# DLRM tower: field embeddings, pairwise bilinear interactions and a top MLP

A Trainium2 kernel in raw Bass, and a series of changes to it. Each change is traced through the code, then its result is given.

The kernel fetches 39 embeddings for 512 samples: four blocks of small tables by one-hot matmuls on the tensor engine, which rebuild each fp32 word from a bf16 upper half and a 16-bit lower half, and six blocks by indirect DMAs from `pool` followed by transposes. ACT copies every block into `eT`; each `quad` step then multiplies weights by `eT` into PSUM banks 0 to 5, VectorE multiplies the result by the partner block into `prod`, and `sel` matmuls sum it into `z_ps`. The z blocks, with dense rows written in by DMA, feed `w1_sb`, all but the last in early rounds through `side_ps`, and two more layers give `y`. ACT, VectorE, the tensor engine and `sp` walk the one list `PLAN` and take their own steps from it; semaphores such as `eT_made`, `ids_half_made`, `hot_used` and `multiplied` order them.

## The inputs

The reference program's inputs, by name, type and shape:

~~~text
dense_ctx: float32 [512, 16]
ids: int32 [512, 39]
tbl_0: float32 [12500, 32]
tbl_1: float32 [125000, 32]
tbl_2: float32 [1000, 32]
tbl_3: float32 [12500, 32]
tbl_4: float32 [12500, 32]
tbl_5: float32 [125000, 32]
tbl_6: float32 [1000, 32]
tbl_7: float32 [1250, 32]
tbl_8: float32 [125000, 32]
tbl_9: float32 [1000, 32]
tbl_10: float32 [1250, 32]
tbl_11: float32 [125000, 32]
tbl_12: float32 [12500, 32]
tbl_13: float32 [125000, 32]
tbl_14: float32 [12500, 32]
tbl_15: float32 [1000, 32]
tbl_16: float32 [1250, 32]
tbl_17: float32 [125000, 32]
tbl_18: float32 [1000, 32]
tbl_19: float32 [12500, 32]
tbl_20: float32 [1250, 32]
tbl_21: float32 [12500, 32]
tbl_22: float32 [1250, 32]
tbl_23: float32 [1000, 32]
tbl_24: float32 [1000, 32]
tbl_25: float32 [1000, 32]
tbl_26: float32 [12500, 32]
tbl_27: float32 [1000, 32]
tbl_28: float32 [12500, 32]
tbl_29: float32 [12500, 32]
tbl_30: float32 [1000, 32]
tbl_31: float32 [1000, 32]
tbl_32: float32 [12500, 32]
tbl_33: float32 [1250, 32]
tbl_34: float32 [1250, 32]
tbl_35: float32 [12500, 32]
tbl_36: float32 [12500, 32]
tbl_37: float32 [1000, 32]
tbl_38: float32 [12500, 32]
W_top1: float32 [757, 512]
b_top1: float32 [512]
W_top2: float32 [512, 256]
b_top2: float32 [256]
W_top3: float32 [256, 1]
L0_rec_w: float32 [32, 741, 32]
~~~

## The kernel

This version passes the check below.

~~~python
from contextlib import ExitStack
import numpy as np
import concourse.bass as bass
from concourse import mybir
ALU = mybir.AluOpType
ACT = mybir.ActivationFunctionType
BF16 = mybir.dt.bfloat16
F16 = mybir.dt.float16
F32 = mybir.dt.float32
I32 = mybir.dt.int32
U16 = mybir.dt.uint16
U8 = mybir.dt.uint8
P = 128
F = 39
K = 32
B = 512
NCHUNK = B // P
G = P // K
NBLK = -(-F // G)
NDENSE = 16
H1, H2 = 512, 256
M1, M2 = H1 // P, H2 // P
TABLE_ROWS = [12500, 125000, 1000, 12500, 12500, 125000, 1000, 1250, 125000, 1000, 1250, 125000, 12500,
              125000, 12500, 1000, 1250, 125000, 1000, 12500, 1250, 12500, 1250, 1000, 1000, 1000, 12500,
              1000, 12500, 12500, 1000, 1000, 12500, 1250, 1250, 12500, 12500, 1000, 12500]
HP = 125
LOOKED = [0, 1, 2, 4]
GATHERED = [J for J in range(NBLK) if J not in LOOKED]
NHOT = len(LOOKED)
SMALL = [f for f in range(F) if TABLE_ROWS[f] == 1000] + [f for f in range(F) if TABLE_ROWS[f] == 1250]
HOT_FIELDS = [SMALL[G * h:G * h + G] for h in range(NHOT)]
NSLICE = [TABLE_ROWS[fields[0]] // HP for fields in HOT_FIELDS]
assert all(TABLE_ROWS[f] == HP * n for fields, n in zip(HOT_FIELDS, NSLICE) for f in fields)
SLICE_BASE = [sum(NSLICE[:h]) for h in range(NHOT)]
ROW_SETS = sorted(set(NSLICE))
HOT_BUFS = 6
_rest = [f for f in range(F) if not any(f in fields for fields in HOT_FIELDS)]
BLOCKS = []
for _J in range(NBLK):
    if _J in LOOKED:
        BLOCKS.append(HOT_FIELDS[LOOKED.index(_J)])
    else:
        BLOCKS.append(_rest[:G])
        _rest = _rest[G:]
assert not _rest
FIELDS_IN = [len(fields) for fields in BLOCKS]
DIAGONAL = [[(2, 0), (0, 1), (1, 2), (1, 3)], [(3, 0), (3, 2)]]
DIAGONAL_PARTS = [[(0, 1, 2), (1, 2, G), (2, 0, 1)], [(3, 0, G)]]
QUADS = []
for _J in range(NBLK):
    QUADS += [(_J, _I, FIELDS_IN[_J]) for _I in range(_J)]
    QUADS.append((_J, _J, 2 if FIELDS_IN[_J] == G else 1))
NQUAD = len(QUADS)
TILE_BASE = [sum(n for _, _, n in QUADS[:q]) for q in range(NQUAD + 1)]
NTILE = TILE_BASE[-1]
FIRST_QUAD = [min(q for q in range(NQUAD) if QUADS[q][0] == J) for J in range(NBLK)]
LAST_QUAD = [max(q for q in range(NQUAD) if QUADS[q][0] == J) for J in range(NBLK)]
W_BASE = [sum(J + 1 for J in range(_J)) for _J in range(NBLK + 1)]
WTILES = W_BASE[NBLK]
PAIRS = [(q, i, min(2, QUADS[q][2] - i)) for q in range(NQUAD) for i in range(0, QUADS[q][2], 2)]
NPAIR = len(PAIRS)
PAIR_OF_TILE = [p for p, (_, _, n) in enumerate(PAIRS) for _ in range(n)]
FIRST_TILE = [TILE_BASE[q] + i for q, i, _ in PAIRS]
PAIRS_THROUGH = [sum(1 for p in PAIRS if p[0] <= q) for q in range(NQUAD)]
TSLOTS = 3
XSLOTS = 6
ZTILES = P // G
ZM = ZTILES // G
NZ = -(-NTILE // ZTILES)
ROUNDS = [[0, 1], [2, 3], [4]]
SEL_LAG = 2
KEEP_LEAD = 3
PACE = 2
Z_LAG = 2
def sources(q):
    J, I, n = QUADS[q]
    if I < J:
        return [[(r, c) for c in range(G)] for r in range(n)]
    if FIELDS_IN[J] == G:
        return DIAGONAL
    return [[pair for pair in DIAGONAL[0] if pair[1] < FIELDS_IN[J]]]
def w_tile(q):
    J, I, _ = QUADS[q]
    return W_BASE[J] + I
def pair_of(a, b):
    i, j = min(a, b), max(a, b)
    return i * (2 * F - i - 1) // 2 + (j - i - 1)
def z_row(t, r):
    return (t // ZTILES) * P + (t % G) * K + (t % ZTILES // G) * G + r
_taken = {(TILE_BASE[q] + i, c) for q in range(NQUAD) for i, tile in enumerate(sources(q)) for _, c in tile}
_free = [[z_row(t, c) for c in range(G) if (t, c) not in _taken] for t in range(NTILE)]
DENSE_ROWS = [(rows[0], rows[1] - rows[0]) for rows in _free if len(rows) == 2][:NDENSE // 2]
assert len(DENSE_ROWS) == NDENSE // 2
DENSE_BLOCKS = sorted({first // P for first, _ in DENSE_ROWS})
def plan():
    steps, done = [], 0
    early = [(m, n) for n in range(len(ROUNDS)) for m in range(M1)]
    since = 0
    def sums(upto, exact):
        nonlocal done
        end = TILE_BASE[upto + 1] if upto >= 0 else 0
        while done < end and (exact or end - done >= G - done % G):
            n = min(G - done % G, end - done)
            steps.append(("sums", done, n))
            done += n
            if done % ZTILES == 0 or done == NTILE:
                steps.append(("z", (done - 1) // ZTILES, sum(s[0] == "sums" for s in steps)))
    def there(zb):
        names = [s[:2] for s in steps]
        return ("z", zb) in names and sum(s[0] == "quad" for s in names[names.index(("z", zb)):]) > Z_LAG
    steps += [("ids", 0), ("lower", 0), ("look", 0, 0, 8), ("ids", 1), ("lower", 1), ("look", 1, 0, 8),
              ("ids", 2), ("keep", 0), ("lower", 2), ("look", 2, 0, 8), ("ids", 3), ("keep", 1), ("lower", 3),
              ("quad", 0), ("look", 3, 0, 2), ("keep", 2), ("quad", 1), ("look", 3, 2, 5), ("quad", 2),
              ("look", 3, 5, 8), ("quad", 3), ("look", 3, 8, 10), ("keep", 4), ("keep", 3)]
    sums(1, True)
    for q in range(4, NQUAD):
        J = QUADS[q][0]
        steps.append(("quad", q))
        since += 1
        for T in GATHERED[1:]:
            if q == FIRST_QUAD[T] - KEEP_LEAD:
                steps.append(("keep", T))
        near = any(0 < FIRST_QUAD[T] - KEEP_LEAD - q <= 1 for T in GATHERED)
        if early and since >= PACE and not near and all(there(zb) for zb in ROUNDS[early[0][1]]):
            steps.append(("early", *early.pop(0)))
            since = 0
        sums(q - SEL_LAG, False)
        sums(q - SEL_LAG - 1, True)
    sums(NQUAD - 2, True)
    steps += [("early", *e) for e in early]
    sums(NQUAD - 1, True)
    return steps
PLAN = plan()
TURNS = [s[1] for s in PLAN if s[0] == "keep"]
SUMS = [s for s in PLAN if s[0] == "sums"]
EARLY = [s[1:] for s in PLAN if s[0] == "early"]
SUMS_THROUGH = [next(i + 1 for i, s in enumerate(SUMS) if s[1] + s[2] >= FIRST_TILE[p] + PAIRS[p][2])
                for p in range(NPAIR)]
assert sorted(TURNS) == list(range(NBLK))
assert [T for T in TURNS if T in LOOKED] == LOOKED and [T for T in TURNS if T in GATHERED] == GATHERED
def turns(J):
    return TURNS.index(J) + 1
def lay_out_weights(w, W_top1):
    wst = np.zeros((G, K, WTILES, G, K), w.dtype)
    w1 = np.zeros((NZ * P, H1), W_top1.dtype)
    for q, (J, I, n) in enumerate(QUADS):
        for i, tile in enumerate(sources(q)):
            for src, c in tile:
                a, b = BLOCKS[J][src], BLOCKS[I][c]
                block = w[:, pair_of(a, b), :]
                wst[src, :, w_tile(q), c, :] = block if a > b else block.T
                w1[z_row(TILE_BASE[q] + i, c)] = W_top1[pair_of(a, b)]
    for i, (first, step) in enumerate(DENSE_ROWS):
        w1[first:first + step + 1:step] = W_top1[F * (F - 1) // 2 + 2 * i:][:2]
    return wst.reshape(P, WTILES * P), w1
def dlrm_tower(nc, tables, hot_tables, ids, hot_ids, dense_t, wst, w1, w2, columns, y):
    with ExitStack() as ctx:
        def sb(name, shape, dt=F32):
            return ctx.enter_context(nc.sbuf_tensor(name, shape, dt))
        def sem(name):
            return ctx.enter_context(nc.semaphore(name))
        ids_sb = sb("ids_sb", [P, NCHUNK * F], I32)
        ident = sb("ident", [P, P])
        sel = sb("sel", [P, ZM, K])
        gathered = {J: sb(f"gathered{J}", [P, NCHUNK, P]) for J in GATHERED}
        eT = sb("eT", [P, NBLK, B])
        w_sb = sb("w_sb", [P, WTILES, P])
        prod = sb("prod", [P, XSLOTS, 2, B])
        row_int = {n: sb(f"row_int{n}", [P, n], I32) for n in ROW_SETS}
        row_of = {n: sb(f"row_of{n}", [P, n]) for n in ROW_SETS}
        hot_ids_sb = sb("hot_ids_sb", [NHOT * G, B], I32)
        ids16 = sb("ids16", [NHOT * G, B], F16)
        spread = sb("spread", [NHOT * G, NHOT * G, HP], F16)
        ids_half = [sb(f"ids_half{h}", [P, G, B], F16) for h in range(NHOT)]
        tabs = sb("tabs", [P, G * K * sum(NSLICE)])
        tab = [tabs[:, G * K * SLICE_BASE[h]:G * K * (SLICE_BASE[h] + NSLICE[h])].rearrange("p (f c) -> p f c", f=G)
               for h in range(NHOT)]
        upper = [tab[h].bitcast(BF16) for h in range(NHOT)]
        bytes_of = [tab[h].bitcast(U8) for h in range(NHOT)]
        lower = [[sb(f"lower{i}_{h}", [P, G, NSLICE[h] * K], BF16) for h in range(NHOT)] for i in range(2)]
        hot = [sb(f"hot{i}", [P, G, B], BF16) for i in range(HOT_BUFS)]
        columns_sb = sb("columns_sb", [P, M1 + 2 * M2])
        b1_sb = columns_sb[:, 0:M1]
        b2_sb = columns_sb[:, M1:M1 + M2]
        w3_sb = columns_sb[:, M1 + M2:]
        w1_sb = sb("w1_sb", [P, NZ, H1])
        w2_sb = sb("w2_sb", [P, M1, H2])
        z_sb = sb("z_sb", [P, NZ, B])
        h_early = [tabs[:, M1 * B * i:M1 * B * (i + 1)].rearrange("p (m b) -> p m b", m=M1) for i in range(2)]
        h1_sum = [prod[:, m // 2, m % 2, :] for m in range(M1)]
        h1_sb = [prod[:, 2 + m // 2, m % 2, :] for m in range(M1)]
        h2_sb = [prod[:, 4, m, :] for m in range(M2)]
        y_sb = prod[0:1, 5, 0, :]
        ps = ctx.enter_context(nc.psum_tensor("ps", [P, 8, B], F32))
        z_ps, side_ps = ps[:, 6, :], ps[:, 7, :]
        look_ps = [[ps[:, bank, :] for bank in banks] for banks in [(4, 5), (6, 7), (4, 5), (6, 7)]]
        h1_ps = [ps[:, bank, :] for bank in (1, 5, 2, 3)]
        h2_ps = [ps[:, bank, :] for bank in (0, 4)]
        y_ps = z_ps[0:1, :]
        ids_in = sem("ids_in")
        hot_ids_in = sem("hot_ids_in")
        tab_in = [sem(f"tab_in{h}") for h in range(NHOT)]
        w_in = [sem(f"w_in{J}") for J in range(NBLK)]
        mlp_in = sem("mlp_in")
        consts_zero = sem("consts_zero")
        consts_made = sem("consts_made")
        pad_zeroed = sem("pad_zeroed")
        rows_numbered = sem("rows_numbered")
        rows_made = sem("rows_made")
        ids16_made = sem("ids16_made")
        spread_made = sem("spread_made")
        ids_spread = sem("ids_spread")
        ids_half_made = sem("ids_half_made")
        lower_made = sem("lower_made")
        hot_made = sem("hot_made")
        hot_used = sem("hot_used")
        rows_in = {J: sem(f"rows_in{J}") for J in GATHERED}
        turned = sem("turned")
        eT_made = sem("eT_made")
        t_made = sem("t_made")
        multiplied = sem("multiplied")
        summed = sem("summed")
        z_kept = sem("z_kept")
        dense_in = {zb: sem(f"dense_in{zb}") for zb in DENSE_BLOCKS}
        early_made = sem("early_made")
        early_kept = sem("early_kept")
        early_added = sem("early_added")
        h1_made = sem("h1_made")
        h1_added = sem("h1_added")
        h1_kept = sem("h1_kept")
        h2_made = sem("h2_made")
        h2_kept = sem("h2_kept")
        y_made = sem("y_made")
        y_kept = sem("y_kept")
        y_out = sem("y_out")
        mlp_loads = [(w1_sb[:, :, :], w1.rearrange("(k p) n -> p k n", p=P)),
                     (w2_sb[:, :, :], w2.rearrange("(k p) n -> p k n", p=P)),
                     (columns_sb[:, :], columns)]
        tab_pieces = [(0, 112), (112, HP)]
        hot_block = [(h, c) for h in range(NHOT) for c in range(NSLICE[h])]
        def wait_z(engine, zb):
            engine.wait_ge(z_kept, zb + 1)
            if zb in DENSE_BLOCKS:
                engine.wait_ge(dense_in[zb], 16 * sum(first // P == zb for first, _ in DENSE_ROWS))
        block = ctx.enter_context(nc.Block())
        @block.sync
        def _(sp):
            def load_table(h):
                for a, b in tab_pieces:
                    sp.dma_start(tab[h][a:b, :, :].rearrange("p f c -> p (f c)"),
                                 hot_tables[h][a:b, :]).then_inc(tab_in[h], 16)
            def load_w(J):
                a, b = W_BASE[J], W_BASE[J + 1]
                sp.dma_start(w_sb[:, a:b, :].rearrange("p t c -> p (t c)"),
                             wst[:, P * a:P * b]).then_inc(w_in[J], 16)
            sp.dma_start(ids_sb[:, :], ids).then_inc(ids_in, 16)
            sp.dma_start(hot_ids_sb[:, :], hot_ids).then_inc(hot_ids_in, 16)
            load_table(0)
            load_table(1)
            load_table(2)
            for J in range(3):
                load_w(J)
            load_table(3)
            for J in range(3, NBLK):
                load_w(J)
            for dst, src in mlp_loads:
                sp.dma_start(dst, src).then_inc(mlp_in, 16)
            for step in PLAN:
                if step[0] == "z" and step[1] in DENSE_BLOCKS:
                    sp.wait_ge(z_kept, step[1] + 1)
                    for i, (first, row_step) in enumerate(DENSE_ROWS):
                        if first // P == step[1]:
                            p = first % P
                            sp.dma_start(z_sb[p:p + row_step + 1:row_step, step[1], :],
                                         dense_t[2 * i:2 * i + 2, :]).then_inc(dense_in[step[1]], 16)
            sp.wait_ge(y_kept, 1)
            sp.dma_start(y.rearrange("b o -> o b"), y_sb).then_inc(y_out, 16)
            sp.wait_ge(y_out, 16)
        @block.gpsimd
        def _(pool):
            pool.memset(ident[:, :], 0.0).then_inc(consts_zero, 1)
            pool.memset(sel[:, :, :], 1.0).then_inc(consts_zero, 1)
            for n in ROW_SETS:
                pool.iota(row_int[n][:, :], pattern=[[1, n]], base=0, channel_multiplier=n).then_inc(rows_numbered, 1)
            pool.wait_ge(consts_zero, 2)
            pool.affine_select(out=ident[:, :], in_=ident[:, :], compare_op=ALU.not_equal, fill=1.0, base=0,
                               pattern=[[-1, P]], channel_multiplier=1).then_inc(consts_made, 1)
            pool.affine_select(out=sel[:, :, :], in_=sel[:, :, :], compare_op=ALU.is_ge, fill=0.0, base=0,
                               pattern=[[P, ZM], [-K, K]], channel_multiplier=1).then_inc(consts_made, 1)
            pool.wait_ge(consts_made, 2)
            pool.affine_select(out=sel[:, :, :], in_=sel[:, :, :], compare_op=ALU.is_ge, fill=0.0, base=K - 1,
                               pattern=[[-P, ZM], [K, K]], channel_multiplier=-1).then_inc(consts_made, 1)
            pool.wait_ge(ids_in, 16)
            fields = [(J, r) for J in GATHERED for r in range(FIELDS_IN[J])]
            for J, r in fields:
                f = BLOCKS[J][r]
                for b in range(NCHUNK):
                    pool.indirect_dma_start(
                        gathered[J][:, b, K * r:K * r + K], None, tables[f],
                        bass.IndirectOffsetOnAxis(ap=ids_sb[:, F * b + f:F * b + f + 1], axis=0),
                    ).then_inc(rows_in[J], 16)
            for i, (m, n) in enumerate(EARLY):
                if n > 0:
                    pool.wait_ge(early_kept, i + 1)
                    if n > 1:
                        pool.wait_ge(early_added, i - 2 * M1 + 1)
                    pool.tensor_tensor(h_early[0][:, m, :], h_early[0][:, m, :], h_early[1][:, m, :],
                                       ALU.add).then_inc(early_added, 1)
        @block.scalar
        def _(act):
            act.wait_ge(hot_ids_in, 16)
            act.activation(ids16[:, :], hot_ids_sb[:, :], ACT.Copy).then_inc(ids16_made, 1)
            act.wait_ge(rows_numbered, len(ROW_SETS))
            for n in ROW_SETS:
                act.activation(row_of[n][:, :], row_int[n][:, :], ACT.Copy).then_inc(rows_made, 1)
            for step in PLAN:
                if step[0] == "ids":
                    h = step[1]
                    act.wait_ge(ids_spread, h + 1)
                    act.activation(ids_half[h][0:HP, :, :], ps[0:HP, 0:G, :], ACT.Copy).then_inc(ids_half_made, 1)
                elif step[0] == "lower":
                    h = step[1]
                    act.wait_ge(tab_in[h], 16 * len(tab_pieces))
                    for i in range(2):
                        act.activation(lower[i][h][0:HP, :, :], bytes_of[h][0:HP, :, 1 - i::4], ACT.Copy,
                                       scale=256.0 if i == 0 else 1.0).then_inc(lower_made, 1)
                elif step[0] == "keep":
                    J = step[1]
                    n = K * FIELDS_IN[J]
                    if J in LOOKED:
                        h = LOOKED.index(J)
                        act.wait_ge(hot_used, SLICE_BASE[h] + NSLICE[h])
                        words = eT[:, J, :]
                        act.activation(words.bitcast(BF16)[:, 1::2], look_ps[h][0], ACT.Copy)
                        act.activation(words.bitcast(U16)[:, 0::2], look_ps[h][1], ACT.Copy).then_inc(eT_made, 1)
                    else:
                        act.wait_ge(turned, GATHERED.index(J) + 1)
                        act.activation(eT[0:n, J, :], side_ps[0:n, :], ACT.Copy).then_inc(eT_made, 1)
                elif step[0] == "z":
                    act.wait_ge(summed, step[2])
                    act.activation(z_sb[:, step[1], :], z_ps, ACT.Copy).then_inc(z_kept, 1)
                elif step[0] == "early":
                    m, n = step[1:]
                    i = EARLY.index((m, n))
                    act.wait_ge(early_made, i + 1)
                    if n == 0:
                        act.wait_ge(mlp_in, 16 * len(mlp_loads))
                        act.wait_ge(lower_made, 2 * NHOT)
                        act.wait_ge(hot_used, len(hot_block))
                        act.activation(h_early[0][:, m, :], side_ps, ACT.Identity,
                                       bias=b1_sb[:, m:m + 1]).then_inc(early_kept, 1)
                    else:
                        if n > 1:
                            act.wait_ge(early_added, i - 2 * M1 + 1)
                        act.activation(h_early[1][:, m, :], side_ps, ACT.Copy).then_inc(early_kept, 1)
            for m in range(M1):
                act.wait_ge(h1_added, m + 1)
                act.activation(h1_sb[m], h1_sum[m], ACT.Relu).then_inc(h1_kept, 1)
            for m in range(M2):
                act.wait_ge(h2_made, m + 1)
                act.activation(h2_sb[m], h2_ps[m], ACT.Relu, bias=b2_sb[:, m:m + 1]).then_inc(h2_kept, 1)
            act.wait_ge(y_made, 1)
            act.activation(y_sb, y_ps, ACT.Copy).then_inc(y_kept, 1)
        @block.vector
        def _(dve):
            n = K * FIELDS_IN[NBLK - 1]
            dve.memset(eT[n:P, NBLK - 1, :], 0.0).then_inc(pad_zeroed, 1)
            dve.wait_ge(consts_made, 3)
            dve.tensor_copy(spread[:, :, :], ident[0:NHOT * G, 0:NHOT * G].rearrange("p (f o) -> p f o", o=1)
                            .broadcast_to([NHOT * G, NHOT * G, HP])).then_inc(spread_made, 1)
            for step in PLAN:
                if step[0] == "look":
                    h, c0, c1 = step[1:]
                    if c0 == 0:
                        dve.wait_ge(rows_made, len(ROW_SETS))
                        dve.wait_ge(ids_half_made, h + 1)
                    for c in range(c0, c1):
                        n = SLICE_BASE[h] + c
                        if n >= HOT_BUFS:
                            dve.wait_ge(hot_used, n - HOT_BUFS + 1)
                        dve.tensor_scalar(hot[n % HOT_BUFS][0:HP, :, :], ids_half[h][0:HP, :, :],
                                          row_of[NSLICE[h]][0:HP, c:c + 1], None, ALU.is_equal).then_inc(hot_made, 1)
                elif step[0] == "quad":
                    q = step[1]
                    J, I, _ = QUADS[q]
                    for p in range(NPAIR):
                        if PAIRS[p][0] != q:
                            continue
                        n = PAIRS[p][2]
                        dve.wait_ge(t_made, p + 1)
                        if q == FIRST_QUAD[J]:
                            dve.wait_ge(eT_made, turns(J))
                        if p >= XSLOTS:
                            dve.wait_ge(summed, SUMS_THROUGH[p - XSLOTS])
                        s = 2 * (p % TSLOTS)
                        dve.tensor_tensor(prod[:, p % XSLOTS, 0:n, :], ps[:, s:s + n, :],
                                          eT[:, I:I + 1, :].broadcast_to([P, n, B]), ALU.mult).then_inc(multiplied, 1)
            for m in range(M1):
                dve.wait_ge(h1_made, m + 1)
                if m == 0:
                    dve.wait_ge(early_kept, len(EARLY))
                    dve.wait_ge(early_added, M1 * (len(ROUNDS) - 1))
                    dve.wait_ge(summed, len(SUMS))
                dve.tensor_tensor(h1_sum[m], h1_ps[m], h_early[0][:, m, :], ALU.add).then_inc(h1_added, 1)
        @block.tensor
        def _(pe):
            side_used = [(eT_made, turns(LOOKED[-1]))]
            def side_free():
                while side_used:
                    pe.wait_ge(*side_used.pop())
            pe.wait_ge(consts_made, 3)
            pe.wait_ge(ids16_made, 1)
            pe.wait_ge(spread_made, 1)
            for step in PLAN:
                if step[0] == "ids":
                    h = step[1]
                    if h > 0:
                        pe.wait_ge(ids_half_made, h)
                    for r in range(G):
                        mm = pe.matmul(ps[0:HP, r, :], spread[:, G * h + r, :], ids16[:, :], start=True, stop=True)
                    mm.then_inc(ids_spread, 1)
                elif step[0] == "look":
                    h, c0, c1 = step[1:]
                    if c0 == 0:
                        pe.wait_ge(tab_in[h], 16 * len(tab_pieces))
                        pe.wait_ge(lower_made, 2 * (h + 1))
                        if h >= 2:
                            pe.wait_ge(eT_made, turns(LOOKED[h - 2]))
                    for c in range(c0, c1):
                        n = SLICE_BASE[h] + c
                        pe.wait_ge(hot_made, n + 1)
                        first, last = c == 0, c == NSLICE[h] - 1
                        for r in range(G):
                            pe.matmul(look_ps[h][0][K * r:K * r + K, :],
                                      upper[h][0:HP, r, 2 * K * c + 1:2 * K * c + 2 * K:2],
                                      hot[n % HOT_BUFS][0:HP, r, :], start=first, stop=last)
                        for i in range(2):
                            for r in range(G):
                                mm = pe.matmul(look_ps[h][1][K * r:K * r + K, :],
                                               lower[i][h][0:HP, r, K * c:K * c + K],
                                               hot[n % HOT_BUFS][0:HP, r, :],
                                               start=(first and i == 0), stop=(last and i == 1))
                        mm.then_inc(hot_used, 1)
                elif step[0] == "keep" and step[1] in GATHERED:
                    J = step[1]
                    n = K * FIELDS_IN[J]
                    pe.wait_ge(rows_in[J], 16 * FIELDS_IN[J] * NCHUNK)
                    side_free()
                    for b in range(NCHUNK):
                        mm = pe.transpose(side_ps[0:n, P * b:P * b + P], gathered[J][:, b, 0:n], ident[:, :])
                    mm.then_inc(turned, 1)
                    side_used.append((eT_made, turns(J)))
                elif step[0] == "quad":
                    q = step[1]
                    J, I, nt = QUADS[q]
                    if q == FIRST_QUAD[J]:
                        pe.wait_ge(eT_made, turns(J))
                        pe.wait_ge(w_in[J], 16)
                        if J == NBLK - 1:
                            pe.wait_ge(pad_zeroed, 1)
                    if q == 0:
                        pe.wait_ge(ids_half_made, NHOT)
                    if q == 1:
                        pe.wait_ge(eT_made, turns(2))
                    for p in range(NPAIR):
                        if PAIRS[p][0] != q:
                            continue
                        _, first, n = PAIRS[p]
                        if p >= TSLOTS:
                            pe.wait_ge(multiplied, p - TSLOTS + 1)
                        for i in range(first, first + n):
                            for src, c0, c1 in DIAGONAL_PARTS[i] if I == J else [(i, 0, G)]:
                                rows, cols = slice(K * src, K * src + K), slice(K * c0, K * c1)
                                mm = pe.matmul(ps[cols, 2 * (p % TSLOTS) + i - first, :], w_sb[rows, w_tile(q), cols],
                                               eT[rows, J, :], start=True, stop=True)
                        mm.then_inc(t_made, 1)
                elif step[0] == "sums":
                    for t in range(step[1], step[1] + step[2]):
                        p = PAIR_OF_TILE[t]
                        u = t % ZTILES
                        if t == step[1] or p != PAIR_OF_TILE[t - 1]:
                            pe.wait_ge(multiplied, p + 1)
                        if t == 0:
                            pe.wait_ge(eT_made, turns(4))
                        elif u == 0:
                            pe.wait_ge(z_kept, t // ZTILES)
                        mm = pe.matmul(z_ps[K * (u % G):K * (u % G) + K, :], sel[:, u // G, :],
                                       prod[:, p % XSLOTS, t - FIRST_TILE[p], :],
                                       start=(u < G), stop=(u >= ZTILES - G or t >= NTILE - G))
                    mm.then_inc(summed, 1)
                elif step[0] == "early":
                    m, n = step[1:]
                    side_free()
                    if n == 0:
                        pe.wait_ge(mlp_in, 16 * len(mlp_loads))
                    for zb in ROUNDS[n]:
                        wait_z(pe, zb)
                        mm = pe.matmul(side_ps, w1_sb[:, zb, P * m:P * m + P], z_sb[:, zb, :],
                                       start=(zb == ROUNDS[n][0]), stop=(zb == ROUNDS[n][-1]))
                    mm.then_inc(early_made, 1)
                    side_used.append((early_kept, EARLY.index((m, n)) + 1))
            for m in range(M1):
                if m == 0:
                    wait_z(pe, NZ - 1)
                    pe.wait_ge(multiplied, NPAIR)
                pe.matmul(h1_ps[m], w1_sb[:, NZ - 1, P * m:P * m + P], z_sb[:, NZ - 1, :],
                          start=True, stop=True).then_inc(h1_made, 1)
            for m in range(M2):
                for k in range(M1):
                    if m == 0:
                        pe.wait_ge(h1_kept, k + 1)
                    mm = pe.matmul(h2_ps[m], w2_sb[:, k, P * m:P * m + P], h1_sb[k],
                                   start=(k == 0), stop=(k == M1 - 1))
                mm.then_inc(h2_made, 1)
            for k in range(M2):
                pe.wait_ge(h2_kept, k + 1)
                mm = pe.matmul(y_ps, w3_sb[:, k:k + 1], h2_sb[k], start=(k == 0), stop=(k == M2 - 1))
            mm.then_inc(y_made, 1)
def kernel(**inputs):
    import concourse.bacc as bacc
    from concourse.bass_utils import run_bass_kernel_spmd
    a = {k: np.asarray(v) for k, v in inputs.items()}
    wst, w1 = lay_out_weights(a["L0_rec_w"], a["W_top1"])
    gathered_fields = [f for J in GATHERED for f in BLOCKS[J]]
    arrays = {f"tbl_{f}": np.ascontiguousarray(a[f"tbl_{f}"]) for f in gathered_fields}
    for h, fields in enumerate(HOT_FIELDS):
        arrays[f"hot_{h}"] = np.concatenate([a[f"tbl_{f}"].reshape(HP, -1) for f in fields], axis=1)
    arrays["ids"] = np.ascontiguousarray(a["ids"].reshape(NCHUNK, P, F).transpose(1, 0, 2).reshape(P, -1))
    arrays["hot_ids"] = np.ascontiguousarray(a["ids"].T[[f for fields in HOT_FIELDS for f in fields]])
    arrays["dense_t"] = np.ascontiguousarray(a["dense_ctx"].T)
    arrays["wst"], arrays["w1"] = wst, w1
    arrays["w2"] = np.ascontiguousarray(a["W_top2"])
    arrays["columns"] = np.concatenate(
        [a[n].reshape(-1, P).T for n in ("b_top1", "b_top2", "W_top3")], axis=1)
    nc = bacc.Bacc("TRN2", target_bir_lowering=False, num_devices=1)
    ap = {name: nc.dram_tensor(name, v.shape, mybir.dt.from_np(v.dtype), kind="ExternalInput").ap()
          for name, v in arrays.items()}
    y = nc.dram_tensor("y", (B, 1), F32, kind="ExternalOutput").ap()
    dlrm_tower(nc, {f: ap[f"tbl_{f}"] for f in gathered_fields}, [ap[f"hot_{h}"] for h in range(NHOT)],
               *(ap[n] for n in ("ids", "hot_ids", "dense_t", "wst", "w1", "w2", "columns")), y)
    r = run_bass_kernel_spmd(nc, [arrays], core_ids=[0])
    return r.results[0]["y"]
~~~

## The check

Each version is built for the chip and then run in the instruction-level simulator with its race detector on. The run must end, and the outputs must be finite and agree with the reference within bounds. A version can fail by a data race (a PSUM bank conflict among them), a semaphore race, a deadlock, NaN or inf, wrong values, a read of memory that it has not written, or a refusal by the build. The simulator fills memory that was never written with NaN and refuses most reads of bytes that still belong to an earlier tile.

## Change 1, to the kernel above

~~~diff
--- before.py
+++ after.py
@@ -108,9 +108,9 @@
     def there(zb):
         names = [s[:2] for s in steps]
         return ("z", zb) in names and sum(s[0] == "quad" for s in names[names.index(("z", zb)):]) > Z_LAG
-    steps += [("ids", 0), ("lower", 0), ("look", 0, 0, 8), ("ids", 1), ("lower", 1), ("look", 1, 0, 8),
-              ("ids", 2), ("keep", 0), ("lower", 2), ("look", 2, 0, 8), ("ids", 3), ("keep", 1), ("lower", 3),
-              ("quad", 0), ("look", 3, 0, 2), ("keep", 2), ("quad", 1), ("look", 3, 2, 5), ("quad", 2),
+    steps += [("ids", 0), ("lower", 0), ("ids", 1), ("look", 0, 0, 3), ("lower", 1), ("ids", 2), ("look", 0, 3, 8),
+              ("keep", 0), ("lower", 2), ("ids", 3), ("look", 1, 0, 8), ("lower", 3), ("keep", 1), ("look", 2, 0, 8),
+              ("keep", 2), ("quad", 0), ("look", 3, 0, 2), ("quad", 1), ("look", 3, 2, 5), ("quad", 2),
               ("look", 3, 5, 8), ("quad", 3), ("look", 3, 8, 10), ("keep", 4), ("keep", 3)]
     sums(1, True)
     for q in range(4, NQUAD):
~~~

The opening steps of `plan()` are reordered so that `ids` and `lower` steps run ahead of earlier `look` steps, and `keep` 2 precedes `quad` 0. Two things are to be checked: whether every wait in the new order can be met by each engine running its own steps in sequence, and whether each `look_ps` bank pair is copied out before its next writer starts.

ACT, VectorE and the tensor engine walk `PLAN`, each taking its own steps. ACT's ids 0, lower 0, ids 1, lower 1, ids 2 need `ids_spread` 1 to 3 and two tables. The tensor engine's ids 1 and ids 2 wait for `ids_half_made` 1 and 2, from ACT's preceding copies. ACT first needs a whole lookup at keep 0, `hot_used` 8, and slices 3 to 7 follow ids 2 on the tensor engine. Its ids 3 precedes look 1, so ACT reaches lower 3, then keep 1 (`hot_used` 16) and keep 2 (24). VectorE waits for the ids copy of each lookup, and for the slice six back before reusing a `hot` buffer. No wait points forward, so all are met.

Look 0 fills banks 4 and 5; look 2 takes them after `eT_made` 1, from keep 0. Look 1 fills 6 and 7; look 3 waits for `turns(1)` = 2. Quad 1's second pair takes 4 and 5 after `turns(2)` = 3. Look 3's banks pass to `z_ps` and `side_ps` after `turns(4)` = 4. Each pair is copied out before its next writer.

Verdict: it passes the check.

Result: the version passed the check.

## Change 2, on top of change 1

~~~diff
--- before.py
+++ after.py
@@ -44,8 +44,8 @@
         _rest = _rest[G:]
 assert not _rest
 FIELDS_IN = [len(fields) for fields in BLOCKS]
-DIAGONAL = [[(2, 0), (0, 1), (1, 2), (1, 3)], [(3, 0), (3, 2)]]
-DIAGONAL_PARTS = [[(0, 1, 2), (1, 2, G), (2, 0, 1)], [(3, 0, G)]]
+DIAGONAL = [[(0, 1), (0, 2), (1, 3)], [(2, 1), (3, 0), (3, 2)]]
+LAST_DIAGONAL = [(2, 0), (0, 1), (1, 2)]
 QUADS = []
 for _J in range(NBLK):
     QUADS += [(_J, _I, FIELDS_IN[_J]) for _I in range(_J)]
@@ -78,7 +78,12 @@
         return [[(r, c) for c in range(G)] for r in range(n)]
     if FIELDS_IN[J] == G:
         return DIAGONAL
-    return [[pair for pair in DIAGONAL[0] if pair[1] < FIELDS_IN[J]]]
+    return [LAST_DIAGONAL]
+def source_rows(q, i):
+    J, I, n = QUADS[q]
+    if I < J:
+        return slice(K * i, K * i + K)
+    return slice(P // n * i, P // n * i + P // n)
 def w_tile(q):
     J, I, _ = QUADS[q]
     return W_BASE[J] + I
@@ -88,9 +93,13 @@
 def z_row(t, r):
     return (t // ZTILES) * P + (t % G) * K + (t % ZTILES // G) * G + r
 _taken = {(TILE_BASE[q] + i, c) for q in range(NQUAD) for i, tile in enumerate(sources(q)) for _, c in tile}
-_free = [[z_row(t, c) for c in range(G) if (t, c) not in _taken] for t in range(NTILE)]
-DENSE_ROWS = [(rows[0], rows[1] - rows[0]) for rows in _free if len(rows) == 2][:NDENSE // 2]
-assert len(DENSE_ROWS) == NDENSE // 2
+_free = [z_row(t, c) for t in range(NTILE) for c in range(G) if (t, c) not in _taken]
+DENSE_ROWS = []
+while len(DENSE_ROWS) < NDENSE // 2:
+    _a, _b = _free[:2]
+    if _a // P == _b // P:
+        DENSE_ROWS.append((min(_a, _b), abs(_a - _b)))
+    _free = _free[2 if _a // P == _b // P else 1:]
 DENSE_BLOCKS = sorted({first // P for first, _ in DENSE_ROWS})
 def plan():
     steps, done = [], 0
@@ -193,7 +202,8 @@
         y_sb = prod[0:1, 5, 0, :]
         ps = ctx.enter_context(nc.psum_tensor("ps", [P, 8, B], F32))
         z_ps, side_ps = ps[:, 6, :], ps[:, 7, :]
-        look_ps = [[ps[:, bank, :] for bank in banks] for banks in [(4, 5), (6, 7), (4, 5), (6, 7)]]
+        look_ps = [[ps[:, bank, :] for bank in banks] for banks in [(0, 1), (2, 3), (0, 1), (6, 7)]]
+        ids_ps = [ps[0:HP, bank:bank + G, :] for bank in (0, 4, 4, 4)]
         h1_ps = [ps[:, bank, :] for bank in (1, 5, 2, 3)]
         h2_ps = [ps[:, bank, :] for bank in (0, 4)]
         y_ps = z_ps[0:1, :]
@@ -317,7 +327,7 @@
                 if step[0] == "ids":
                     h = step[1]
                     act.wait_ge(ids_spread, h + 1)
-                    act.activation(ids_half[h][0:HP, :, :], ps[0:HP, 0:G, :], ACT.Copy).then_inc(ids_half_made, 1)
+                    act.activation(ids_half[h][0:HP, :, :], ids_ps[h], ACT.Copy).then_inc(ids_half_made, 1)
                 elif step[0] == "lower":
                     h = step[1]
                     act.wait_ge(tab_in[h], 16 * len(tab_pieces))
@@ -414,18 +424,18 @@
             for step in PLAN:
                 if step[0] == "ids":
                     h = step[1]
-                    if h > 0:
+                    if h > 1:
                         pe.wait_ge(ids_half_made, h)
                     for r in range(G):
-                        mm = pe.matmul(ps[0:HP, r, :], spread[:, G * h + r, :], ids16[:, :], start=True, stop=True)
+                        mm = pe.matmul(ids_ps[h][:, r, :], spread[:, G * h + r, :], ids16[:, :], start=True, stop=True)
                     mm.then_inc(ids_spread, 1)
                 elif step[0] == "look":
                     h, c0, c1 = step[1:]
                     if c0 == 0:
                         pe.wait_ge(tab_in[h], 16 * len(tab_pieces))
                         pe.wait_ge(lower_made, 2 * (h + 1))
-                        if h >= 2:
-                            pe.wait_ge(eT_made, turns(LOOKED[h - 2]))
+                        if h == 2:
+                            pe.wait_ge(eT_made, turns(LOOKED[0]))
                     for c in range(c0, c1):
                         n = SLICE_BASE[h] + c
                         pe.wait_ge(hot_made, n + 1)
@@ -469,10 +479,9 @@
                         if p >= TSLOTS:
                             pe.wait_ge(multiplied, p - TSLOTS + 1)
                         for i in range(first, first + n):
-                            for src, c0, c1 in DIAGONAL_PARTS[i] if I == J else [(i, 0, G)]:
-                                rows, cols = slice(K * src, K * src + K), slice(K * c0, K * c1)
-                                mm = pe.matmul(ps[cols, 2 * (p % TSLOTS) + i - first, :], w_sb[rows, w_tile(q), cols],
-                                               eT[rows, J, :], start=True, stop=True)
+                            rows = source_rows(q, i)
+                            mm = pe.matmul(ps[:, 2 * (p % TSLOTS) + i - first, :], w_sb[rows, w_tile(q), :],
+                                           eT[rows, J, :], start=True, stop=True)
                         mm.then_inc(t_made, 1)
                 elif step[0] == "sums":
                     for t in range(step[1], step[1] + step[2]):
@@ -505,13 +514,13 @@
                     pe.wait_ge(multiplied, NPAIR)
                 pe.matmul(h1_ps[m], w1_sb[:, NZ - 1, P * m:P * m + P], z_sb[:, NZ - 1, :],
                           start=True, stop=True).then_inc(h1_made, 1)
-            for m in range(M2):
-                for k in range(M1):
-                    if m == 0:
-                        pe.wait_ge(h1_kept, k + 1)
+            for k in range(M1):
+                pe.wait_ge(h1_kept, k + 1)
+                for m in range(M2):
                     mm = pe.matmul(h2_ps[m], w2_sb[:, k, P * m:P * m + P], h1_sb[k],
                                    start=(k == 0), stop=(k == M1 - 1))
-                mm.then_inc(h2_made, 1)
+                    if k == M1 - 1:
+                        mm.then_inc(h2_made, 1)
             for k in range(M2):
                 pe.wait_ge(h2_kept, k + 1)
                 mm = pe.matmul(y_ps, w3_sb[:, k:k + 1], h2_sb[k], start=(k == 0), stop=(k == M2 - 1))
~~~

The diagonal tiles, dense rows and h2 loop are reworked, and the lookup and id matmuls move to other PSUM banks through `look_ps` and `ids_ps`. Two things are to be checked: whether `quad` 0 writes banks 0 and 1 only after `keep` 2 has read `look_ps[2]`, and whether `source_rows`, `DIAGONAL` and `DENSE_ROWS` place every pair and dense row exactly once.

`look_ps[2]` now names banks 0 and 1. Quad 0 is pair 0, and `s = 2 * (p % TSLOTS)` is 0, so its tiles also go to banks 0 and 1. ACT's keep 2 waits for `hot_used` 24, then reads bank 0 and bank 1. On the tensor engine quad 0 directly follows look 2 and waits for `eT_made` `turns(0)` = 1, `w_in[0]` and `ids_half_made` 4. These come from keep 0 and the ids 3 copy, both ahead of keep 2 in ACT's order, and from a DMA that `sp` starts without waiting. The first wait for `turns(2)` = 3 stands under `q == 1`, so nothing holds quad 0 back until keep 2 has read.

`DIAGONAL` names the six pairs of four fields once each, sources 0 and 1 on rows 0 to 63 and 2 and 3 on rows 64 to 127. `DENSE_ROWS` draws 16 distinct free rows. That place holds.

Once `hot_used` is 24, quad 0's first matmul writes bank 0 while keep 2 reads it. The Trainium skill's page "PSUM — Partial Sum Buffer" says the hardware does not arbitrate such a pair.

Verdict: it fails with a data race.

Result: the version failed with a data race.

~~~text
PsumBankConflict: PSUM bank conflict (core 0): Activation READ(ps) and the earlier PE WRITE(ps) both use PSUM bank 0, partitions 0-31, and nothing orders them: the earlier instruction is PE instruction #305 and engine Activation is only synchronized with PE instructions through #304. Two engines may not access one 2048-byte PSUM bank within the same 32-partition quadrant at the same time, reads included and whether or not their bytes overlap (here partitions 0-127 on PE and 0-127 on Activation): the bank is one single-ported RAM per partition and the hardware does not arbitrate. On trn2 the NEFF runs to completion and NRT reports TRAINIUM_NC_ERROR_TYPE_PSUM_COLLISION (NRT_EXEC_COMPLETED_WITH_ERR, code 1004), a colliding read can return corrupted data and a colliding Activation or DVE write is mostly dropped; measured for every pairing of a PE write, an Activation read or write and a DVE read or write in one block, clean across quadrants and across banks. Order the two with a semaphore wait, or put them on different banks. (neuron-cc's scheduler fences such pairs, in a pass concourse does not run; Tile serializes the accesses to each PSUM bank.)
[cut]
~~~

## Change 3, to the kernel above

~~~diff
--- before.py
+++ after.py
@@ -72,6 +72,7 @@
 KEEP_LEAD = 3
 PACE = 2
 Z_LAG = 2
+PAUSE = 256
 def sources(q):
     J, I, n = QUADS[q]
     if I < J:
@@ -187,6 +188,7 @@
         w2_sb = sb("w2_sb", [P, M1, H2])
         z_sb = sb("z_sb", [P, NZ, B])
         h_early = [tabs[:, M1 * B * i:M1 * B * (i + 1)].rearrange("p (m b) -> p m b", m=M1) for i in range(2)]
+        pause = sb("pause", [P, PAUSE])
         h1_sum = [prod[:, m // 2, m % 2, :] for m in range(M1)]
         h1_sb = [prod[:, 2 + m // 2, m % 2, :] for m in range(M1)]
         h2_sb = [prod[:, 4, m, :] for m in range(M2)]
@@ -215,6 +217,7 @@
         hot_made = sem("hot_made")
         hot_used = sem("hot_used")
         rows_in = {J: sem(f"rows_in{J}") for J in GATHERED}
+        paused = sem("paused")
         turned = sem("turned")
         eT_made = sem("eT_made")
         t_made = sem("t_made")
@@ -292,13 +295,19 @@
                                pattern=[[-P, ZM], [K, K]], channel_multiplier=-1).then_inc(consts_made, 1)
             pool.wait_ge(ids_in, 16)
             fields = [(J, r) for J in GATHERED for r in range(FIELDS_IN[J])]
-            for J, r in fields:
+            pauses = 0
+            for n, (J, r) in enumerate(fields):
                 f = BLOCKS[J][r]
                 for b in range(NCHUNK):
                     pool.indirect_dma_start(
                         gathered[J][:, b, K * r:K * r + K], None, tables[f],
                         bass.IndirectOffsetOnAxis(ap=ids_sb[:, F * b + f:F * b + f + 1], axis=0),
                     ).then_inc(rows_in[J], 16)
+                    if n < len(fields) - 1 or b < NCHUNK - 1:
+                        if pauses:
+                            pool.wait_ge(paused, pauses)
+                        pool.memset(pause[:, :], 0.0).then_inc(paused, 1)
+                        pauses += 1
             for i, (m, n) in enumerate(EARLY):
                 if n > 0:
                     pool.wait_ge(early_kept, i + 1)
@@ -404,7 +413,7 @@
                 dve.tensor_tensor(h1_sum[m], h1_ps[m], h_early[0][:, m, :], ALU.add).then_inc(h1_added, 1)
         @block.tensor
         def _(pe):
-            side_used = [(eT_made, turns(LOOKED[-1]))]
+            side_used = []
             def side_free():
                 while side_used:
                     pe.wait_ge(*side_used.pop())
~~~

A memset of a new `pause` buffer follows each indirect gather but the last, and `side_used` now starts as an empty list. Two things are to be checked: whether the `paused` waits order each memset after the one before it, and whether the first transpose into `side_ps` comes after `keep` 4 has read bank 7.

The gathered blocks hold 5 × 4 + 3 = 23 fields, which makes 92 gathers and, without the last, 91 memsets. Each memset increments `paused` by 1, and the memset after k others first does `pool.wait_ge(paused, pauses)` with `pauses` equal to k. Those k increments belong to memsets already issued on the same engine, so each memset follows the completion of the one before, and no wait is stuck.

`look_ps[3]` is banks 6 and 7, and `side_ps` is bank 7. `PLAN` ends its opening with look 3's slices 8 to 9, keep 4, keep 3. For keep 4 ACT waits for `hot_used` 34, then reads bank 6 and, in its second activation, bank 7. For keep 3 the tensor engine waits for `rows_in[3]` 256, calls `side_free()` and transposes into `side_ps`. `side_used` is empty, so that call waits for nothing. The engine's last wait on `eT_made` was for `turns(2)` = 3 at quad 3, while keep 4 makes the count 4. Transposes into bank 7 and ACT's read of bank 7 are unordered: a race that can also replace the lookup's low halves.

Verdict: it fails with a data race.

Result: the version failed with a data race.

~~~text
PsumBankConflict: PSUM bank conflict (core 0): Activation READ(ps) and the earlier PE WRITE(ps) both use PSUM bank 7, partitions 0-31, and nothing orders them: the earlier instruction is PE instruction #444 and engine Activation is only synchronized with PE instructions through #440. Two engines may not access one 2048-byte PSUM bank within the same 32-partition quadrant at the same time, reads included and whether or not their bytes overlap (here partitions 0-127 on PE and 0-127 on Activation): the bank is one single-ported RAM per partition and the hardware does not arbitrate. On trn2 the NEFF runs to completion and NRT reports TRAINIUM_NC_ERROR_TYPE_PSUM_COLLISION (NRT_EXEC_COMPLETED_WITH_ERR, code 1004), a colliding read can return corrupted data and a colliding Activation or DVE write is mostly dropped; measured for every pairing of a PE write, an Activation read or write and a DVE read or write in one block, clean across quadrants and across banks. Order the two with a semaphore wait, or put them on different banks. (neuron-cc's scheduler fences such pairs, in a pass concourse does not run; Tile serializes the accesses to each PSUM bank.)
[cut]
~~~

## Change 4, to the kernel above

~~~diff
--- before.py
+++ after.py
@@ -460,7 +460,6 @@
                             pe.wait_ge(pad_zeroed, 1)
                     if q == 0:
                         pe.wait_ge(ids_half_made, NHOT)
-                    if q == 1:
                         pe.wait_ge(eT_made, turns(2))
                     for p in range(NPAIR):
                         if PAIRS[p][0] != q:
~~~

The tensor engine's wait for `eT_made` at `turns(2)` moves from the start of `quad` 1 to the start of `quad` 0. Two things are to be checked: whether `keep` 2 can finish without any tensor engine work placed after that wait, and whether the matmuls of `quad` 1 into banks 4 and 5 still follow the reads of `look_ps[2]`.

`turns(2)` is 3, so quad 0 now waits until ACT has finished keep 2. ACT's order up to there is ids 3, keep 1, lower 3, keep 2. The ids 3 copy needs `ids_spread` 4, keep 1 needs `hot_used` 16, lower 3 needs `tab_in[3]` 32, and keep 2 needs `hot_used` 24. On the tensor engine look 1, look 2 and ids 3 all stand before quad 0 in `PLAN`. Table 3 is loaded by `sp`, which waits for nothing before it. VectorE makes the one-hots of look 2 ahead of its own quad 0 step, needing earlier slices of `hot_used` and the ids 2 copy. Nothing that keep 2 needs lies behind the new wait, so it is met.

Quad 1 has pairs 1 and 2, in banks 2 and 3 and banks 4 and 5; `look_ps[2]` is banks 4 and 5. The tensor engine reaches quad 1 after quad 0 in its own stream, and `eT_made` never falls. Its count of 3 comes from keep 2's second activation, after both reads. The matmuls into banks 4 and 5 still follow them.

Verdict: it passes the check.

Result: the version passed the check.

## Change 5, to the kernel above

~~~diff
--- before.py
+++ after.py
@@ -424,8 +424,8 @@
                     if c0 == 0:
                         pe.wait_ge(tab_in[h], 16 * len(tab_pieces))
                         pe.wait_ge(lower_made, 2 * (h + 1))
-                        if h >= 2:
-                            pe.wait_ge(eT_made, turns(LOOKED[h - 2]))
+                        if h == 2:
+                            pe.wait_ge(eT_made, turns(LOOKED[0]))
                     for c in range(c0, c1):
                         n = SLICE_BASE[h] + c
                         pe.wait_ge(hot_made, n + 1)
~~~

The tensor engine's wait on `eT_made` before a lookup is now made for lookup 2 alone, so lookup 3 starts without it. Two things are to be checked: whether the remaining `lower_made` wait puts lookup 3 after `keep` 1 has read banks 6 and 7, and whether lookup 2 still follows the reads of `look_ps[0]` in banks 4 and 5.

Lookups 1 and 3 share banks 6 and 7, and keep 1 reads them on ACT. Before slice 0 of lookup 3 the tensor engine still waits for `lower_made` `2 * (h + 1)` = 8. Each lower step adds 2, so lowers 0 to 2 reach only 6, and a count of 8 needs both activations of lower 3. `PLAN` has `("ids", 3), ("keep", 1), ("lower", 3)`, so ACT issues the two reads of keep 1 before lower 3. The Trainium skill's page "PSUM — Partial Sum Buffer" states that ScalarE's queue is strict FIFO and that an increment on an engine instruction fires on its completion. A count of 8 therefore stands behind keep 1's reads of banks 6 and 7.

Lookup 2 writes banks 4 and 5, where lookup 0 left its sums. For `h == 2` the wait is `turns(LOOKED[0])`, with `LOOKED[0]` = 0, which is 1. The first `eT_made` increment sits on keep 0's second activation, the read of bank 5, queued after the read of bank 4. Lookup 2 follows both reads.

Verdict: it passes the check.

Result: the version passed the check.

## Change 6, to the kernel above

This one passes the check and is taken as given; a later change starts from it.

~~~diff
--- before.py
+++ after.py
@@ -292,7 +292,8 @@
                                pattern=[[-P, ZM], [K, K]], channel_multiplier=-1).then_inc(consts_made, 1)
             pool.wait_ge(ids_in, 16)
             fields = [(J, r) for J in GATHERED for r in range(FIELDS_IN[J])]
-            for J, r in fields:
+            pauses = 0
+            for n, (J, r) in enumerate(fields):
                 f = BLOCKS[J][r]
                 for b in range(NCHUNK):
                     pool.indirect_dma_start(
~~~

## Change 7, on top of change 6

~~~diff
--- before.py
+++ after.py
@@ -72,6 +72,7 @@
 KEEP_LEAD = 3
 PACE = 2
 Z_LAG = 2
+PAUSE = 256
 def sources(q):
     J, I, n = QUADS[q]
     if I < J:
@@ -187,6 +188,7 @@
         w2_sb = sb("w2_sb", [P, M1, H2])
         z_sb = sb("z_sb", [P, NZ, B])
         h_early = [tabs[:, M1 * B * i:M1 * B * (i + 1)].rearrange("p (m b) -> p m b", m=M1) for i in range(2)]
+        pause = sb("pause", [P, PAUSE])
         h1_sum = [prod[:, m // 2, m % 2, :] for m in range(M1)]
         h1_sb = [prod[:, 2 + m // 2, m % 2, :] for m in range(M1)]
         h2_sb = [prod[:, 4, m, :] for m in range(M2)]
@@ -215,6 +217,7 @@
         hot_made = sem("hot_made")
         hot_used = sem("hot_used")
         rows_in = {J: sem(f"rows_in{J}") for J in GATHERED}
+        paused = sem("paused")
         turned = sem("turned")
         eT_made = sem("eT_made")
         t_made = sem("t_made")
@@ -300,6 +303,11 @@
                         gathered[J][:, b, K * r:K * r + K], None, tables[f],
                         bass.IndirectOffsetOnAxis(ap=ids_sb[:, F * b + f:F * b + f + 1], axis=0),
                     ).then_inc(rows_in[J], 16)
+                    if n < len(fields) - 1 or b < NCHUNK - 1:
+                        if pauses:
+                            pool.wait_ge(paused, pauses)
+                        pool.memset(pause[:, :], 0.0).then_inc(paused, 1)
+                        pauses += 1
             for i, (m, n) in enumerate(EARLY):
                 if n > 0:
                     pool.wait_ge(early_kept, i + 1)
~~~

A new `pause` buffer and `paused` semaphore are added, and `pool` issues a memset of `pause` after every indirect gather except the last. Two things are to be checked: whether each `paused` wait asks for a count that earlier memsets alone reach, and whether `pause` fits in SBUF beside the other buffers without touching their bytes.

Blocks 3 and 5 to 8 have four fields and block 9 has three, so `fields` has 23 entries and the loop issues 92 gathers. The test leaves out the last, so there are 91 memsets. The first has `pauses` 0 and no wait; the one after k others waits for `paused` k and adds 1. Only these memsets increment `paused`, and the k that a wait asks for stand earlier in `pool`'s own stream. The last wait asks for 90. No gather or other engine enters the count, so every wait is met, and each write of `pause` follows the completion of the one before.

`pause` takes 256 × 4 = 1024 bytes per partition. The other buffers add up to 199,360 bytes: among them `w_sb` 28,160, `prod` 24,576, the six `hot` buffers 24,576, `eT` 20,480 and `tabs` 17,408. The total is 200,384, and the Trainium skill's page "SBUF — State Buffer" leaves about 208 KiB, 212,992 bytes. `pause` is its own `sb` allocation, no view of another, so its zeros reach no data.

Verdict: it passes the check.

Result: the version passed the check.

## Change 8, on top of change 1

~~~diff
--- before.py
+++ after.py
@@ -44,8 +44,8 @@
         _rest = _rest[G:]
 assert not _rest
 FIELDS_IN = [len(fields) for fields in BLOCKS]
-DIAGONAL = [[(2, 0), (0, 1), (1, 2), (1, 3)], [(3, 0), (3, 2)]]
-DIAGONAL_PARTS = [[(0, 1, 2), (1, 2, G), (2, 0, 1)], [(3, 0, G)]]
+DIAGONAL = [[(0, 1), (0, 2), (1, 3)], [(2, 1), (3, 0), (3, 2)]]
+LAST_DIAGONAL = [(2, 0), (0, 1), (1, 2)]
 QUADS = []
 for _J in range(NBLK):
     QUADS += [(_J, _I, FIELDS_IN[_J]) for _I in range(_J)]
@@ -78,7 +78,12 @@
         return [[(r, c) for c in range(G)] for r in range(n)]
     if FIELDS_IN[J] == G:
         return DIAGONAL
-    return [[pair for pair in DIAGONAL[0] if pair[1] < FIELDS_IN[J]]]
+    return [LAST_DIAGONAL]
+def source_rows(q, i):
+    J, I, n = QUADS[q]
+    if I < J:
+        return slice(K * i, K * i + K)
+    return slice(P // n * i, P // n * i + P // n)
 def w_tile(q):
     J, I, _ = QUADS[q]
     return W_BASE[J] + I
@@ -88,9 +93,13 @@
 def z_row(t, r):
     return (t // ZTILES) * P + (t % G) * K + (t % ZTILES // G) * G + r
 _taken = {(TILE_BASE[q] + i, c) for q in range(NQUAD) for i, tile in enumerate(sources(q)) for _, c in tile}
-_free = [[z_row(t, c) for c in range(G) if (t, c) not in _taken] for t in range(NTILE)]
-DENSE_ROWS = [(rows[0], rows[1] - rows[0]) for rows in _free if len(rows) == 2][:NDENSE // 2]
-assert len(DENSE_ROWS) == NDENSE // 2
+_free = [z_row(t, c) for t in range(NTILE) for c in range(G) if (t, c) not in _taken]
+DENSE_ROWS = []
+while len(DENSE_ROWS) < NDENSE // 2:
+    _a, _b = _free[:2]
+    if _a // P == _b // P:
+        DENSE_ROWS.append((min(_a, _b), abs(_a - _b)))
+    _free = _free[2 if _a // P == _b // P else 1:]
 DENSE_BLOCKS = sorted({first // P for first, _ in DENSE_ROWS})
 def plan():
     steps, done = [], 0
@@ -193,7 +202,8 @@
         y_sb = prod[0:1, 5, 0, :]
         ps = ctx.enter_context(nc.psum_tensor("ps", [P, 8, B], F32))
         z_ps, side_ps = ps[:, 6, :], ps[:, 7, :]
-        look_ps = [[ps[:, bank, :] for bank in banks] for banks in [(4, 5), (6, 7), (4, 5), (6, 7)]]
+        look_ps = [[ps[:, bank, :] for bank in banks] for banks in [(0, 1), (2, 3), (0, 1), (6, 7)]]
+        ids_ps = [ps[0:HP, bank:bank + G, :] for bank in (0, 4, 4, 4)]
         h1_ps = [ps[:, bank, :] for bank in (1, 5, 2, 3)]
         h2_ps = [ps[:, bank, :] for bank in (0, 4)]
         y_ps = z_ps[0:1, :]
@@ -317,7 +327,7 @@
                 if step[0] == "ids":
                     h = step[1]
                     act.wait_ge(ids_spread, h + 1)
-                    act.activation(ids_half[h][0:HP, :, :], ps[0:HP, 0:G, :], ACT.Copy).then_inc(ids_half_made, 1)
+                    act.activation(ids_half[h][0:HP, :, :], ids_ps[h], ACT.Copy).then_inc(ids_half_made, 1)
                 elif step[0] == "lower":
                     h = step[1]
                     act.wait_ge(tab_in[h], 16 * len(tab_pieces))
@@ -414,18 +424,18 @@
             for step in PLAN:
                 if step[0] == "ids":
                     h = step[1]
-                    if h > 0:
+                    if h > 1:
                         pe.wait_ge(ids_half_made, h)
                     for r in range(G):
-                        mm = pe.matmul(ps[0:HP, r, :], spread[:, G * h + r, :], ids16[:, :], start=True, stop=True)
+                        mm = pe.matmul(ids_ps[h][:, r, :], spread[:, G * h + r, :], ids16[:, :], start=True, stop=True)
                     mm.then_inc(ids_spread, 1)
                 elif step[0] == "look":
                     h, c0, c1 = step[1:]
                     if c0 == 0:
                         pe.wait_ge(tab_in[h], 16 * len(tab_pieces))
                         pe.wait_ge(lower_made, 2 * (h + 1))
-                        if h >= 2:
-                            pe.wait_ge(eT_made, turns(LOOKED[h - 2]))
+                        if h == 2:
+                            pe.wait_ge(eT_made, turns(LOOKED[0]))
                     for c in range(c0, c1):
                         n = SLICE_BASE[h] + c
                         pe.wait_ge(hot_made, n + 1)
@@ -460,7 +470,6 @@
                             pe.wait_ge(pad_zeroed, 1)
                     if q == 0:
                         pe.wait_ge(ids_half_made, NHOT)
-                    if q == 1:
                         pe.wait_ge(eT_made, turns(2))
                     for p in range(NPAIR):
                         if PAIRS[p][0] != q:
@@ -469,10 +478,9 @@
                         if p >= TSLOTS:
                             pe.wait_ge(multiplied, p - TSLOTS + 1)
                         for i in range(first, first + n):
-                            for src, c0, c1 in DIAGONAL_PARTS[i] if I == J else [(i, 0, G)]:
-                                rows, cols = slice(K * src, K * src + K), slice(K * c0, K * c1)
-                                mm = pe.matmul(ps[cols, 2 * (p % TSLOTS) + i - first, :], w_sb[rows, w_tile(q), cols],
-                                               eT[rows, J, :], start=True, stop=True)
+                            rows = source_rows(q, i)
+                            mm = pe.matmul(ps[:, 2 * (p % TSLOTS) + i - first, :], w_sb[rows, w_tile(q), :],
+                                           eT[rows, J, :], start=True, stop=True)
                         mm.then_inc(t_made, 1)
                 elif step[0] == "sums":
                     for t in range(step[1], step[1] + step[2]):
@@ -505,13 +513,13 @@
                     pe.wait_ge(multiplied, NPAIR)
                 pe.matmul(h1_ps[m], w1_sb[:, NZ - 1, P * m:P * m + P], z_sb[:, NZ - 1, :],
                           start=True, stop=True).then_inc(h1_made, 1)
-            for m in range(M2):
-                for k in range(M1):
-                    if m == 0:
-                        pe.wait_ge(h1_kept, k + 1)
+            for k in range(M1):
+                pe.wait_ge(h1_kept, k + 1)
+                for m in range(M2):
                     mm = pe.matmul(h2_ps[m], w2_sb[:, k, P * m:P * m + P], h1_sb[k],
                                    start=(k == 0), stop=(k == M1 - 1))
-                mm.then_inc(h2_made, 1)
+                    if k == M1 - 1:
+                        mm.then_inc(h2_made, 1)
             for k in range(M2):
                 pe.wait_ge(h2_kept, k + 1)
                 mm = pe.matmul(y_ps, w3_sb[:, k:k + 1], h2_sb[k], start=(k == 0), stop=(k == M2 - 1))
~~~

The diagonal tiles, dense rows and h2 loop are reworked, `look_ps` and `ids_ps` get new banks, and the `turns(2)` wait moves to `quad` 0. Two things are to be checked: whether lookup 3 writes banks 6 and 7 only after `ids_ps[3]` has been read, and whether the rows from `source_rows` meet zero weights wherever `DIAGONAL` names no pair.

`ids_ps[3]` is banks 4 to 7 and `look_ps[3]` is 6 and 7. On the tensor engine quad 0 precedes lookup 3 and waits for `ids_half_made` 4. Each ids step gives one increment, on the activation that reads `ids_ps[h]`, so 4 means that ids 3 has been read. Lookup 3 writes after that. Ids 1 is the first writer of banks 4 to 7, and ids 2 and 3 wait for counts 2 and 3.

On a full diagonal, `source_rows` gives tile 0 the rows of sources 0 and 1, and tile 1 those of 2 and 3. `wst` starts as zeros and is filled only at `DIAGONAL`'s (source, column) pairs. In tile 0 columns 1 and 2 come from source 0 alone and 3 from source 1; in tile 1 column 1 comes from source 2, and 0 and 2 from source 3. All else meets zeros. The last block uses all rows with (2, 0), (0, 1), (1, 2), and its pad rows are zeroed.

Quad 0 writes banks 0 and 1, lookup 2's pair, after `eT_made` 3, from keep 2.

Verdict: it passes the check.

Result: the version passed the check.

## Change 9, on top of change 8

~~~diff
--- before.py
+++ after.py
@@ -434,8 +434,8 @@
                     if c0 == 0:
                         pe.wait_ge(tab_in[h], 16 * len(tab_pieces))
                         pe.wait_ge(lower_made, 2 * (h + 1))
-                        if h == 2:
-                            pe.wait_ge(eT_made, turns(LOOKED[0]))
+                        if h >= 2:
+                            pe.wait_ge(eT_made, turns(LOOKED[h - 2]))
                     for c in range(c0, c1):
                         n = SLICE_BASE[h] + c
                         pe.wait_ge(hot_made, n + 1)
~~~

The tensor engine's wait on `eT_made` before a lookup now applies to lookups 2 and 3, each waiting for the lookup two before it. Two things are to be checked: whether `keep` 1 can finish before lookup 3 without needing its result, and whether banks 6 and 7 are free of unread `ids_ps[3]` values when lookup 3 starts.

For lookup 3 the added wait is `turns(LOOKED[1])`, and `LOOKED[1]` is 1, so it asks for `eT_made` 2, which keep 1 supplies. ACT reaches keep 1 after ids 3 and lower 3, which need `ids_spread` 4 and `tab_in[3]` 32. Keep 1 itself needs `hot_used` 16, the last slice of look 1. On the tensor engine ids 3 and look 1 stand before look 2, quad 0 and look 3, and the table load on `sp` waits for nothing. Keep 1 uses no result of lookup 3. Quad 0, just ahead of lookup 3, has already waited for `turns(2)` = 3, so a count of 2 is present when the new wait is reached. It holds up nothing.

`ids_ps[3]` covers banks 4 to 7. ACT's ids 3 copy reads them and makes `ids_half_made` 4, and quad 0 waits for that count before lookup 3 in the same stream. Lookup 3 also waits for `lower_made` 8, whose last two increments come from lower 3, queued on ACT after that copy. Banks 6 and 7 hold nothing unread when lookup 3 writes them.

Verdict: it passes the check.

Result: the version passed the check.

## Change 10, on top of change 5

~~~diff
--- before.py
+++ after.py
@@ -193,7 +193,8 @@
         y_sb = prod[0:1, 5, 0, :]
         ps = ctx.enter_context(nc.psum_tensor("ps", [P, 8, B], F32))
         z_ps, side_ps = ps[:, 6, :], ps[:, 7, :]
-        look_ps = [[ps[:, bank, :] for bank in banks] for banks in [(4, 5), (6, 7), (4, 5), (6, 7)]]
+        look_ps = [[ps[:, bank, :] for bank in banks] for banks in [(0, 1), (2, 3), (0, 1), (6, 7)]]
+        ids_ps = [ps[0:HP, bank:bank + G, :] for bank in (0, 4, 4, 4)]
         h1_ps = [ps[:, bank, :] for bank in (1, 5, 2, 3)]
         h2_ps = [ps[:, bank, :] for bank in (0, 4)]
         y_ps = z_ps[0:1, :]
@@ -317,7 +318,7 @@
                 if step[0] == "ids":
                     h = step[1]
                     act.wait_ge(ids_spread, h + 1)
-                    act.activation(ids_half[h][0:HP, :, :], ps[0:HP, 0:G, :], ACT.Copy).then_inc(ids_half_made, 1)
+                    act.activation(ids_half[h][0:HP, :, :], ids_ps[h], ACT.Copy).then_inc(ids_half_made, 1)
                 elif step[0] == "lower":
                     h = step[1]
                     act.wait_ge(tab_in[h], 16 * len(tab_pieces))
@@ -414,10 +415,10 @@
             for step in PLAN:
                 if step[0] == "ids":
                     h = step[1]
-                    if h > 0:
+                    if h > 1:
                         pe.wait_ge(ids_half_made, h)
                     for r in range(G):
-                        mm = pe.matmul(ps[0:HP, r, :], spread[:, G * h + r, :], ids16[:, :], start=True, stop=True)
+                        mm = pe.matmul(ids_ps[h][:, r, :], spread[:, G * h + r, :], ids16[:, :], start=True, stop=True)
                     mm.then_inc(ids_spread, 1)
                 elif step[0] == "look":
                     h, c0, c1 = step[1:]
~~~

Lookups 0 to 2 move to banks 0 to 3, and the id matmuls after the first move to banks 4 to 7 through `ids_ps`. Two things are to be checked: whether the unwaited `ids` 1 matmuls write banks that nothing still needs, and whether `quad` 0 writes banks 0 and 1 only after `keep` 2 has read `look_ps[2]`.

Ids 0 writes banks 0 to 3 and look 0 writes 0 and 1. `ids_ps[1]` starts at bank 4, and `if h > 1:` leaves ids 1 without a wait. No earlier step on the tensor engine writes banks 4 to 7 and no copy reads them, so ids 1 overwrites nothing needed. Ids 2 and ids 3 wait for `ids_half_made` 2 and 3. This place holds.

Lookup 2 now leaves its sums in banks 0 and 1. Quad 0 is pair 0, slot 0, also banks 0 and 1; its first matmul takes source 0 to column quarter 1, partitions 32 to 63 of bank 0. The tensor engine reaches it after look 2 and ids 3, with waits for `eT_made` 1, `w_in[0]` and `ids_half_made` 4. The newest ACT step among these is the ids 3 copy. ACT then still has keep 1, lower 3 with its table wait, and keep 2, which reads bank 0. The first wait for `turns(2)` = 3 stands under `q == 1`, after quad 0. The quad 0 write and keep 2's read of bank 0 are unordered, and the lookup sums can be overwritten unread.

Verdict: it fails with a data race.

Result: the version failed with a data race.

~~~text
PsumBankConflict: PSUM bank conflict (core 0): PE WRITE(ps) and the earlier Activation READ(ps) both use PSUM bank 0, partitions 32-63, and nothing orders them: the earlier instruction is Activation instruction #20 and engine PE is only synchronized with Activation instructions through #15. Two engines may not access one 2048-byte PSUM bank within the same 32-partition quadrant at the same time, reads included and whether or not their bytes overlap (here partitions 0-127 on Activation and 32-63 on PE): the bank is one single-ported RAM per partition and the hardware does not arbitrate. On trn2 the NEFF runs to completion and NRT reports TRAINIUM_NC_ERROR_TYPE_PSUM_COLLISION (NRT_EXEC_COMPLETED_WITH_ERR, code 1004), a colliding read can return corrupted data and a colliding Activation or DVE write is mostly dropped; measured for every pairing of a PE write, an Activation read or write and a DVE read or write in one block, clean across quadrants and across banks. Order the two with a semaphore wait, or put them on different banks. (neuron-cc's scheduler fences such pairs, in a pass concourse does not run; Tile serializes the accesses to each PSUM bank.)
[cut]
~~~
